# A change to a kernel

A Trainium2 kernel in raw Bass. Each change is traced through the code before it is run; then its result is given, and at the end why.

## The inputs

From the reference program:

~~~python
kernel_name = 'mk_decoder_postln_d1_seqx_r8_b4dd00'
~~~

The reference program's inputs, by name, type and shape:

~~~text
x: float32 [4, 256, 256]
ctx_1024: float32 [4, 256, 128]
L0_attn_wq: float32 [2048, 256]
L0_attn_wk: float32 [2048, 256]
L0_attn_wv: float32 [2048, 256]
L0_attn_wo: float32 [256, 2048]
L0_attn_q_norm_w: float32 [128]
L0_attn_k_norm_w: float32 [128]
L0_attn_rope_cos: float32 [256, 64]
L0_attn_rope_sin: float32 [256, 64]
L0_xattn_in_proj_w: float32 [256, 128]
L0_xattn_conv_w: float32 [256, 4]
L0_xattn_conv_b: float32 [256]
L0_xattn_x_proj_w: float32 [40, 256]
L0_xattn_dt_proj_w: float32 [256, 8]
L0_xattn_dt_proj_b: float32 [256]
L0_xattn_A_log: float32 [256, 16]
L0_xattn_D: float32 [256]
L0_ffn_gate_kernel: float32 [256, 8]
L0_ffn_wi_0: float32 [8, 256, 256]
L0_ffn_wi_1: float32 [8, 256, 256]
L0_ffn_wo: float32 [8, 256, 256]
~~~

## The kernel

This version passes the check below. Parts that the changes do not touch are left out, as marked.

~~~python
from contextlib import ExitStack
import numpy as np
import concourse.bass as bass
from concourse import mybir
ALU = mybir.AluOpType
ACT = mybir.ActivationFunctionType
F32 = mybir.dt.float32
F32R = mybir.dt.float32r
I32 = mybir.dt.int32
ds = bass.ds
P = 128
B, T, D = 4, 256, 256
N = B * T
NT = T // P
KD = D // P
HEADS, DH = 16, 128
G = 4
GROUPS = HEADS // G
GW = G * DH
DM, DI, DS, DC, DR = 128, 256, 16, 4, 8
NC = DI // P
E, M = 8, 256
KM = M // P
CAP = 50.0
RMS_EPS, LN_EPS = 1e-6, 1e-5
CAP_SCALE = DH ** -0.5 / CAP
MAGIC = float(0x5F3759DF)
HI, LO = 0, 1
K, Q, V = 0, 1, 2
FILLS = [(K, 0), (Q, 0), (K, 1), (Q, 1), (V, 0), (V, 1)]
NF = len(FILLS)
K_TURN, O_TURN, Q_TURN, Y_TURN, TURNS, EVACS, FIRST = 0, 2, 4, 6, 7, 6, 4
NEWTON = 3
CHAIN = 3 + 3 * NEWTON
def build(nc, xT, x, wkqv, woT, qw, kw, cosT, sinT, ctxT, in_projT, channels, x_projT,
          dt_projT, gate, experts, out):
    with ExitStack() as ctx:
        def sb(name, shape, dt=F32):
            return ctx.enter_context(nc.sbuf_tensor(name, shape, dt))
        def sem(name):
            return ctx.enter_context(nc.semaphore(name))
        bank = [ctx.enter_context(nc.psum_tensor(f"bank{i}", [P, 512], F32)) for i in range(8)]
# ... lines 43 to 66 left out
        rz = sb("rz", [P, 2, NT])
# ... lines 68 to 76 left out
        cb_s, db_s, dsk_s = chan[:, :, 0], chan[:, :, 1], chan[:, :, 2]
        cw_s, al_s = chan[:, :, 3:3 + DC], chan[:, :, 3 + DC:3 + DC + DS]
        a_s = sb("a_s", [P, NC, DS])
        u_s = sb("u_s", [P, NC, N])
        delta = sb("delta", [P, NC, N])
        du = sb("du", [P, NC, N])
        y_m = sb("y_m", [P, NC, N])
# ... lines 84 to 99 left out
        cwt = sb("cwt", [P, B * NT, E])
        m1 = sb("m1", [P, B * NT])
        m2 = sb("m2", [P, B * NT])
        mr = sb("mr", [P, B * NT])
        w1 = sb("w1", [P, B * NT])
        w2 = sb("w2", [P, B * NT])
        h_odd = sb("h_odd", [P, 2, KM, 512], F32R)
        xT_raw = [o_s[:, :, :].rearrange("p t n -> p (t n)"), oT[:, :, :].rearrange("p h t -> p (h t)")]
        xd_s = pT[:, :, :].rearrange("p a b -> p (a b)")[:, 0:N]
        one_p = xn[:, :, :, :].rearrange("p b t d -> p (b t d)").rearrange("p (c n) -> p c n", c=NC)
        wq_raw = wraw[:, :].rearrange("p (x k n) -> p x k n", x=3, k=KD)
        wq_hl = whl[:, :, :].rearrange("p h (x k n) -> p h x k n", x=3, k=KD)
        wf_raw = wraw[:, :].rearrange("p (s m k n) -> p s m k n", s=2, m=3, k=KD)
# ... lines 113 to 122 left out
        s_wraw = [sem(f"raw_loaded{x}") for x in range(3)]
        s_xn = sem("xn_loaded")
        s_eraw = [sem(f"expert_loaded{p}") for p in range(2)]
        s_const, s_ones = sem("constants_made"), sem("ones_made")
        s_inproj, s_conv, s_u, s_xdbl, s_xds, s_xdhi, s_xdhl = (sem(n) for n in (
            "inproj_done", "conv_tap", "u_ready", "xdbl_done", "xdbl_copied", "xdbl_high", "xdbl_split"))
        s_dt, s_z, s_e, s_w, s_ln, s_drop, s_log1p, s_delta = (sem(n) for n in (
            "dt_done", "z_read", "exp_of_z", "one_plus", "ln_done", "dropped", "log1p_done", "delta_ready"))
        s_du, s_ready, s_tap0 = sem("du_ready"), sem("a_ready"), sem("conv_first_tap")
        s_xhi, s_xsplit, s_fac = sem("x_high"), sem("x_split"), sem("factors")
        s_whi, s_split = sem("w_high"), [sem(f"w_split{x}") for x in range(3)]
        s_proj, s_copied, s_squared, s_stat, s_scaled = (sem(n) for n in (
            "projected", "proj_copied", "squared", "norm_step", "q_scaled"))
        s_turned, s_evac, s_yadd, s_scores, s_tanh, s_exp, s_masked = (sem(n) for n in (
            "turned", "turn_copied", "y_added", "scored", "tanh_done", "exp_done", "masked"))
        s_pv, s_rz, s_onorm = sem("pv_done"), sem("z_inverted"), sem("o_normed")
        s_fcur, s_ystart = sem("score_factors"), sem("y_started")
        s_cur, s_bc, s_bcfree, s_dA, s_dbu, s_scan, s_ysum = (sem(n) for n in (
            "group_columns", "bc_spread", "bc_used", "dA_ready", "dbu_ready", "scanned", "y_summed"))
# ... lines 142 to 148 left out
        def bcast(ap, shape):
            return ap.broadcast_to(shape)
        @block.sync
        def _(sp):
# ... lines 153 to 168 left out
            with sp.Fori(0, GROUPS - 1) as i:
                for x_ in range(3):
                    sp.wait_ge(s_split[x_], i + 1)
                    src = wkqv[ds(i + 1, 1), x_].rearrange("o (k p) n -> p (o k) n", p=P)
                    sp.dma_start(wq_raw[:, x_], src).then_inc(s_wraw[x_], 16)
            sp.wait_ge(s_delta, 2)
            sp.dma_start(xn[:, :, :, :], x.rearrange("(b t p) d -> p b t d", p=P, t=NT)).then_inc(s_xn, 16)
            for x_ in range(3):
# ... lines 177 to 191 left out
        def _(pe):
            def three_pass(dst, pairs):
                for n, (s, m) in enumerate(pairs):
                    pe.matmul(dst, s[HI], m[HI], start=n == 0, stop=False)
                    pe.matmul(dst, s[HI], m[LO], start=False, stop=False)
                    last = pe.matmul(dst, s[LO], m[HI], start=False, stop=n == len(pairs) - 1)
                return last
            def fill(U, b, f, first_of_group=None):
                part, t = FILLS[f]
                if isinstance(U, int) and U == 0:
                    if f >= 2:
                        pe.wait_ge(s_copied, f - 1)
                else:
                    pe.wait_ge(s_copied, U * NF + (f - 1))
                if first_of_group is not None:
                    pe.wait_ge(s_split[part], first_of_group + 1)
                at = b * T + t * P
                pairs = [((xhl[:, HI, k, at:at + P], xhl[:, LO, k, at:at + P]),
                          (wq_hl[:, HI, part, k, :], wq_hl[:, LO, part, k, :])) for k in range(KD)]
                three_pass(proj[f % 2][:, :], pairs).then_inc(s_proj, 1)
            pe.wait_ge(s_inw, 16)
            for half in range(2):
                pe.wait_ge(s_ctx[half], 16)
                for c in range(NC):
                    pe.matmul(bank[2 + 2 * half + c][:, :], in_w[:, c * P:(c + 1) * P],
                              ctx_s[:, half * 512:(half + 1) * 512], start=True, stop=True).then_inc(s_inproj, 1)
            def x_dbl(half):
                pe.wait_ge(s_u, 2 * half + 2)
                pe.wait_ge(s_small, 16 * 2)
                for c in range(NC):
                    last = pe.matmul(bank[6 + half][:, :], xp_w[:, c, :], u_s[:, c, half * 512:(half + 1) * 512],
                                     start=c == 0, stop=c == NC - 1)
                last.then_inc(s_xdbl, 1)
            def dt(half):
                pe.wait_ge(s_xds, half + 1)
                for c in range(NC):
                    pe.matmul(bank[2 + 2 * half + c][:, :], dt_w[:, c * P:(c + 1) * P],
                              xd_s[:, half * 512:(half + 1) * 512], start=True, stop=True).then_inc(s_dt, 1)
            pe.wait_ge(s_xsplit, KD)
            fill(0, 0, 0, 0)
            x_dbl(0)
            dt(0)
            fill(0, 0, 1, 0)
            fill(0, 0, 2)
            fill(0, 0, 3)
            x_dbl(1)
            fill(0, 0, 4, 0)
            dt(1)
            fill(0, 0, 5)
            def turns(n, src):
                for h in range(G):
                    last = pe.transpose(turn[n % 2][:, h * P:(h + 1) * P], src[:, h * DH:(h + 1) * DH], ident[:, :])
                last.then_inc(s_turned, 1)
            def turn_k(V_, t, n):
                pe.wait_ge(s_copied, V_ * NF + (2 * t + 1))
                turns(n, qk[:, 2 * t])
            def turn_q(V_, t, n):
                pe.wait_ge(s_scaled, V_ * 2 + (t + 1))
                turns(n, qk[:, 2 * t + 1])
            def scores(U, h):
                if h == 0:
                    pe.wait_ge(s_evac, U * EVACS + FIRST)
                if h >= 2:
                    pe.wait_ge(s_tanh, U * 4 + (h - 1))
                pe.matmul(score[h % 2][:, 0:T], kT[:, h, 0:P], qT[:, h, :], start=True, stop=True)
                pe.matmul(score[h % 2][:, T:T + P], kT[:, h, P:T], qT[:, h, P:T],
                          start=True, stop=True).then_inc(s_scores, 1)
            def values(U, u, h):
                pe.wait_ge(s_masked, U * 4 + (h + 1))
                if h == 0:
                    pe.wait_ge(s_copied, U * NF + NF)
                else:
                    pe.wait_ge(s_onorm, U * 4 + h)
                W = DH + 1
                pe.matmul(pv_bank[:, 0:W], pT[:, h, 0:P], v_s[:, u % 2, 0, h, :], start=True, stop=True)
                pe.matmul(pv_bank[:, T:T + W], pT[:, h, P:2 * P], v_s[:, u % 2, 0, h, :], start=True, stop=False)
                pe.matmul(pv_bank[:, T:T + W], pT[:, h, 2 * P:3 * P], v_s[:, u % 2, 1, h, :],
                          start=False, stop=True).then_inc(s_pv, 1)
            def spread(U, i, u, j):
                if u == 0 and j == 0:
                    pe.wait_ge(s_cur, i + 1)
                pe.wait_ge(s_bcfree, U * 4 + (j + 1))
                for s in range(2):
                    one_hot = bcast(sel[:, s * G + j:s * G + j + 1], [P, P])
                    for part in (HI, LO):
                        last = pe.matmul(bc_bank[:, s * T:(s + 1) * T], one_hot, xd_hl[:, part, u * T:(u + 1) * T],
                                         start=part == HI, stop=part == LO)
                last.then_inc(s_bc, 1)
            def turn_o(U, t, n):
                if t == 0:
                    pe.wait_ge(s_onorm, U * 4 + G)
                turns(n, o_s[:, t])
            def project_out(i, n):
                for t in range(NT):
                    for h in range(G):
                        w = wo_s[:, ds(i * G + h, 1), :].rearrange("p o n -> p (o n)")
                        last = pe.matmul(turn[n % 2][:, t * D:(t + 1) * D], oT[:, h, t * P:(t + 1) * P], w,
                                         start=h == 0, stop=h == G - 1)
                last.then_inc(s_turned, 1)
            def unit(i, u, after, after2):
                U = i * B + u
                first, second = (i + 1 if u == B - 1 else None), (i + 1 if u == B - 2 else None)
                n0 = TURNS * u
                evacs = U * EVACS + FIRST
                def ahead(f):
                    if f >= 2 and after:
                        fill(U + 1, (u + 1) % B, f, first if f == 4 else None)
                    if f < 2 and after2:
                        if f == 0 and u == 0:
                            pe.wait_ge(s_xsplit, 2 * KD)
                        fill(U + 2, (u + 2) % B, f, second)
                spread(U, i, u, 0)
                scores(U, 0)
                scores(U, 1)
                ahead(2)
                scores(U, 2)
                values(U, u, 0)
                ahead(3)
                spread(U, i, u, 1)
                scores(U, 3)
                values(U, u, 1)
                ahead(4)
                values(U, u, 2)
                if after:
                    pe.wait_ge(s_evac, evacs)
                    turn_k(U + 1, 0, n0 + K_TURN)
                    pe.wait_ge(s_yadd, U + 1)
                    turn_k(U + 1, 1, n0 + K_TURN + 1)
                ahead(5)
                values(U, u, 3)
                spread(U, i, u, 2)
                ahead(0)
                if after:
                    pe.wait_ge(s_evac, evacs + (K_TURN + 1))
                    turn_o(U, 0, n0 + O_TURN)
                    pe.wait_ge(s_evac, evacs + (K_TURN + 2))
                    turn_o(U, 1, n0 + O_TURN + 1)
                else:
                    turn_o(U, 0, n0)
                    pe.wait_ge(s_yadd, U + 1)
                    turn_o(U, 1, n0 + 1)
                ahead(1)
                if after:
                    for t in range(NT):
                        pe.wait_ge(s_evac, evacs + (O_TURN + t + 1))
                        turn_q(U + 1, t, n0 + Q_TURN + t)
                spread(U, i, u, 3)
                if after:
                    pe.wait_ge(s_evac, evacs + (Q_TURN + 1))
                    project_out(i, n0 + Y_TURN)
                else:
                    pe.wait_ge(s_evac, evacs + 2)
                    project_out(i, n0 + 2)
# ... lines 345 to 382 left out
            def hidden(S, e, slot, half):
                if half == 0:
                    pe.wait_ge(s_esplit, e + 1)
                for m in range(KM):
                    if not (isinstance(S, int) and S == 0):
                        pe.wait_ge(s_h, S * 2 + (m - 1))
                    for w, s_done in ((0, s_h0), (1, s_h1)):
                        pairs = [((wf_hl[:, HI, slot, w, k, m * P:(m + 1) * P], wf_hl[:, LO, slot, w, k, m * P:(m + 1) * P]),
                                  (xhl[:, HI, k, half * 512:(half + 1) * 512], xhl[:, LO, k, half * 512:(half + 1) * 512]))
                                 for k in range(KD)]
                        three_pass(bank[2 * m + w][:, :], pairs).then_inc(s_done, 1)
            def down(S, slot, par):
                pe.wait_ge(s_hlo, S * 2 + 2)
                for r in range(2):
                    pe.wait_ge(s_outfree, S * 2 + (r + 1))
                    for t in range(2):
                        at = (2 * r + t) * P
                        pairs = [((h_hl[par][:, HI, m, at:at + P], h_hl[par][:, LO, m, at:at + P]),
                                  (wf_hl[:, HI, slot, 2, m, :], wf_hl[:, LO, slot, 2, m, :])) for m in range(KM)]
                        last = three_pass(bank[4 + r][:, t * D:(t + 1) * D], pairs)
                    last.then_inc(s_out, 1)
            pe.wait_ge(s_x2hl, B)
            hidden(0, 0, 0, 0)
            def experts_pair(i, last_pair):
                for q in range(4):
                    S = i * 4 + q
                    if not (last_pair and q == 3):
                        nq = (q + 1) % 4
                        e = i * 2 + ((q + 1) // 2)
                        hidden(S + 1, e, nq // 2, nq % 2)
                    down(S, q // 2, q % 2)
# ... lines 414 to 417 left out
        def _(act):
            def copy_proj(U, par, f):
                part, t = FILLS[f]
                act.wait_ge(s_proj, U * NF + (f + 1))
                if part == V:
                    act.activation(v_s[:, par, t, :, 0:DH], proj[f % 2][:, :].rearrange("p (h d) -> p h d", h=G),
                                   ACT.Copy).then_inc(s_copied, 1)
                else:
                    if not (isinstance(U, int) and U == 0):
                        act.wait_ge(s_squared, U * 4 + (f - 3))
                    act.activation(qk[:, f, :], proj[f % 2][:, :], ACT.Copy).then_inc(s_copied, 1)
            for k in range(KD):
                act.dma_start(xT_raw[k], xT[k * P:(k + 1) * P, :]).then_inc(s_x, 16)
            for x_ in range(3):
                act.dma_start(wq_raw[:, x_], wkqv[0, x_].rearrange("(k p) n -> p k n", p=P)).then_inc(s_wraw[x_], 16)
            def high_x(half):
                for k in range(KD):
                    act.activation(xhl[:, HI, k, half * 512:(half + 1) * 512], xT_raw[k][:, half * 512:(half + 1) * 512],
                                   ACT.Copy).then_inc(s_xhi, 1)
            def high_w(part):
                act.wait_ge(s_wraw[part], 16)
                act.activation(wq_hl[:, HI, part], wq_raw[:, part], ACT.Copy).then_inc(s_whi, 1)
            def silu_u(half):
                for c in range(NC):
                    act.wait_ge(s_conv, half * (DC - 1) * NC + (DC - 2) * NC + c + 1)
                    act.activation(u_s[:, c, half * 512:(half + 1) * 512], y_m[:, c, half * 512:(half + 1) * 512],
                                   ACT.Silu, bias=cb_s[:, c:c + 1]).then_inc(s_u, 1)
            def copy_xdbl(half):
                act.wait_ge(s_xdbl, half + 1)
                act.activation(xd_s[:, half * 512:(half + 1) * 512], bank[6 + half][:, :], ACT.Copy).then_inc(s_xds, 1)
            def read_z(half):
                at = slice(half * 512, (half + 1) * 512)
                for c in range(NC):
                    z = bank[2 + 2 * half + c][:, :]
                    act.wait_ge(s_dt, 2 * half + c + 1)
                    act.activation(du[:, c, at], z, ACT.Abs, bias=db_s[:, c:c + 1])
                    last = act.activation(y_m[:, c, at], z, ACT.Relu, bias=db_s[:, c:c + 1])
                last.then_inc(s_z, 1)
            def exp_z(half):
                at = slice(half * 512, (half + 1) * 512)
                act.wait_ge(s_z, half + 1)
                act.activation(delta[:, :, at], du[:, :, at], ACT.Exp, scale=-1.0).then_inc(s_e, 1)
            def ln_z(half):
                at = slice(half * 512, (half + 1) * 512)
                act.wait_ge(s_w, half + 1)
                act.wait_ge(s_e, half + 1)
                act.activation(du[:, :, at], one_p[:, :, at], ACT.Ln).then_inc(s_ln, 1)
            def first_tap(half):
                for c in range(NC):
                    act.wait_ge(s_inproj, 2 * half + c + 1)
                    act.activation(y_m[:, c, half * 512:(half + 1) * 512], bank[2 + 2 * half + c][:, :], ACT.Copy,
                                   scale=cw_s[:, c, DC - 1:DC]).then_inc(s_tap0, 1)
            act.wait_ge(s_chan, 16)
            first_tap(0)
            act.wait_ge(s_x, 16 * KD)
            high_x(0)
            high_w(K)
            first_tap(1)
            high_w(Q)
            high_x(1)
            high_w(V)
            silu_u(0)
            copy_proj(0, 0, 0)
            copy_xdbl(0)
            read_z(0)
            silu_u(1)
            copy_proj(0, 0, 1)
            exp_z(0)
            act.activation(a_s[:, :, :], al_s[:, :, :], ACT.Exp).then_inc(s_ready, 1)
            copy_proj(0, 0, 2)
            copy_proj(0, 0, 3)
            copy_xdbl(1)
            ln_z(0)
            copy_proj(0, 0, 4)
            read_z(1)
            exp_z(1)
            copy_proj(0, 0, 5)
            def turned(n, count):
                act.wait_ge(s_turned, count + 1)
                return turn[n % 2][:, :].rearrange("p (h t) -> p h t", h=G)
            def copy_turned(dst, t, n, count):
                act.activation(dst[:, :, t * P:(t + 1) * P], turned(n, count), ACT.Copy).then_inc(s_evac, 1)
            def copy_k(t, n, count):
                src = turned(n, count)
                for h in range(G):
                    last = act.activation(kT[:, h, t * P:(t + 1) * P], src[:, h, :], ACT.Copy, scale=f_cur[:, h:h + 1])
                last.then_inc(s_evac, 1)
            def softcap(U, u, h):
                act.wait_ge(s_scores, U * 4 + (h + 1))
                act.activation(pT[:, h, 0:T], score[h % 2][:, 0:T], ACT.Tanh, scale=rs[:, u % 2, 0, h:h + 1])
                act.activation(pT[:, h, T:T + P], score[h % 2][:, T:T + P], ACT.Tanh,
                               scale=rs[:, u % 2, 2, h:h + 1]).then_inc(s_tanh, 1)
            def exps(U, h):
                act.wait_ge(s_tanh, U * 4 + (h + 1))
                act.activation(pT[:, h, :], pT[:, h, :], ACT.Exp, scale=CAP).then_inc(s_exp, 1)
            def decay(U, u, j):
                if u == 2 and j == 0:
                    act.wait_ge(s_delta, 2)
                act.wait_ge(s_scan, U * 4 + (j + 1))
                for c in range(NC):
                    last = act.activation(dA[:, j % 2, c, :], delta[:, c, u * T:(u + 1) * T], ACT.Exp,
                                          scale=a_cur[:, c, j:j + 1])
                last.then_inc(s_dA, 1)
            def unit(i, u, after, after2):
                U = i * B + u
                n0, count = TURNS * u, U * TURNS + FIRST
                def ahead(f):
                    if f >= 2 and after:
                        copy_proj(U + 1, (u + 1) % 2, f)
                    if f < 2 and after2:
                        copy_proj(U + 2, u % 2, f)
                softcap(U, u, 0)
                exps(U, 0)
                softcap(U, u, 1)
                exps(U, 1)
                ahead(2)
                softcap(U, u, 2)
                exps(U, 2)
                ahead(3)
                decay(U, u, 1)
                softcap(U, u, 3)
                exps(U, 3)
                ahead(4)
                if after:
                    if u == B - 1:
                        act.wait_ge(s_fcur, i + 2)
                    copy_k(0, n0 + K_TURN, count + K_TURN)
                    copy_k(1, n0 + K_TURN + 1, count + (K_TURN + 1))
                decay(U, u, 2)
                ahead(5)
                decay(U, u, 3)
                ahead(0)
                for t in range(NT):
                    k = (O_TURN if after else 0) + t
                    copy_turned(oT, t, n0 + k, count + k)
                if after:
                    for t in range(NT):
                        copy_turned(qT, t, n0 + Q_TURN + t, count + (Q_TURN + t))
                ahead(1)
                if after:
                    if u == B - 1:
                        act.wait_ge(s_cur, i + 2)
                    decay(U + 1, (u + 1) % B, 0)
            act.wait_ge(s_fcur, 1)
            for t in range(NT):
                copy_k(t, t, t)
            ln_z(1)
            copy_proj(1, 1, 0)
            for t in range(NT):
                copy_turned(qT, t, t, NT + t)
            copy_proj(1, 1, 1)
            act.wait_ge(s_delta, 1)
            act.wait_ge(s_cur, 1)
            decay(0, 0, 0)
# ... lines 572 to 576 left out
            for b in range(B):
                act.wait_ge(s_mid, b + 1)
                act.activation(tanh_s[:, b], y_acc[:, b], ACT.Tanh, scale=0.5).then_inc(s_tanh, 1)
            for b in range(B):
                act.wait_ge(s_x2T, b + 1)
                act.activation(x2T[:, :, b * T:(b + 1) * T], bank[b % 4][:, :].rearrange("p (k t) -> p k t", k=KD),
                               ACT.Copy).then_inc(s_x2c, 1)
            act.wait_ge(s_ge, 1)
            act.activation(w1[:, :], m2[:, :], ACT.Exp).then_inc(s_ge, 1)
            def silu(S, m):
                act.wait_ge(s_h0, S * 2 + (m + 1))
                act.activation(sg[:, m, :], bank[2 * m][:, :], ACT.Silu).then_inc(s_sg, 1)
            def high(S, par, m):
                act.wait_ge(s_h, S * 2 + (m + 1))
                act.activation(h_hl[par][:, HI, m, :], h32[:, par, m, :], ACT.Copy).then_inc(s_hhi, 1)
            def step(S, par):
                silu(S, 0)
                silu(S, 1)
                high(S, par, 0)
                high(S, par, 1)
# ... lines 597 to 600 left out
        def _(dve):
            dve.memset(xp_w[:, :, :], 0.0)
            dve.memset(dt_w[:, :], 0.0).then_inc(s_zeroed, 1)
            dve.memset(rz[:, :, :], 0.0).then_inc(s_scan, 2)
            dve.wait_ge(s_chan, 16)
            for half in range(2):
                for tap in range(1, DC):
                    for c in range(NC):
# ... lines 609 to 612 left out
                        if tap == 1:
                            dve.wait_ge(s_tap0, n + 1)
                        else:
                            dve.wait_ge(s_conv, half * (DC - 1) * NC + (tap - 2) * NC + c + 1)
                        dve.scalar_tensor_tensor(out=acc, in0=src, scalar=w, in1=acc, op0=ALU.mult,
                                                 op1=ALU.add).then_inc(s_conv, 1)
            def split_high(i, part):
                dve.wait_ge(s_wraw[part], i * 16 + 16)
                dve.tensor_copy(wq_hl[:, HI, part], wq_raw[:, part]).then_inc(s_whi, 1)
            def split(i, part):
                split_high(i, part)
                dve.wait_ge(s_whi, i * 3 + (part + 1))
                dve.tensor_tensor(wq_hl[:, LO, part], wq_raw[:, part], wq_hl[:, HI, part].bitcast(F32),
                                  ALU.subtract).then_inc(s_split[part], 1)
            dve.wait_ge(s_tab, 96)
            dve.tensor_tensor(cos_s[:, :], cos_s[:, :], cos_s[:, :], ALU.mult)
# ... lines 629 to 632 left out
            dve.tensor_scalar(f_s[:, :], f_s[:, :], norm_w[:, 0:1], norm_w[:, 1:2], ALU.mult, ALU.mult).then_inc(s_fac, 1)
            def squares_of(U, x_):
                dve.wait_ge(s_copied, U * NF + (x_ + 1))
                if not (isinstance(U, int) and U == 0 and x_ == 0):
                    dve.wait_ge(s_squared, U * 4 + x_)
                for h in range(G):
                    col = qk[:, x_, h * DH:(h + 1) * DH]
                    last = dve.tensor_tensor_reduce(squares[:, h * DH:(h + 1) * DH], col, col, 1.0, 0.0, ALU.mult, ALU.add, ss[:, x_, h:h + 1])
                last.then_inc(s_squared, 1)
# ... lines 642 to 655 left out
            def norm_factors(U, par):
                c2 = CAP_SCALE ** 2
                def first():
                    dve.wait_ge(s_squared, U * 4 + 4)
                    dve.tensor_scalar(nx[:, 1::2, :], ss[:, 1::2, :], 1.0 / DH, RMS_EPS, ALU.mult, ALU.add)
                    return dve.tensor_scalar(nx[:, 0::2, :], ss[:, 0::2, :], 1.0 / (DH * c2), RMS_EPS / c2, ALU.mult, ALU.add)
                return chain_steps(nx[:, :, :], ny[:, :, :], nt[:, :, :], first, rs[:, par], s_stat, U * CHAIN)
            def run(steps, n=CHAIN):
                for _ in range(n):
                    next(steps, None)
            def one_plus(half):
                at = slice(half * 512, (half + 1) * 512)
                dve.wait_ge(s_e, half + 1)
                dve.tensor_scalar(one_p[:, :, at], delta[:, :, at], 1.0, None, ALU.add).then_inc(s_w, 1)
            def make_delta(half):
                at = slice(half * 512, (half + 1) * 512)
                dve.wait_ge(s_ln, half + 1)
                for c in range(NC):
                    last = dve.scalar_tensor_tensor(out=one_p[:, c, at], in0=one_p[:, c, at], scalar=-1.0, in1=delta[:, c, at],
                                                    op0=ALU.add, op1=ALU.subtract)
                last.then_inc(s_drop, 1)
                yield
                dve.wait_ge(s_drop, half + 1)
                dve.tensor_tensor(du[:, :, at], du[:, :, at], one_p[:, :, at], ALU.subtract).then_inc(s_log1p, 1)
                yield
                dve.wait_ge(s_log1p, half + 1)
                dve.tensor_tensor(delta[:, :, at], du[:, :, at], y_m[:, :, at], ALU.add).then_inc(s_delta, 1)
                yield
                dve.wait_ge(s_delta, half + 1)
                dve.tensor_tensor(du[:, :, at], delta[:, :, at], u_s[:, :, at], ALU.mult).then_inc(s_du, 1)
                yield
            def split_xdbl(half):
                at = slice(half * 512, (half + 1) * 512)
                dve.wait_ge(s_xds, half + 1)
                dve.tensor_copy(xd_hl[:, HI, at], xd_s[:, at]).then_inc(s_xdhi, 1)
                dve.wait_ge(s_xdhi, half + 1)
                dve.tensor_tensor(xd_hl[:, LO, at], xd_s[:, at], xd_hl[:, HI, at].bitcast(F32), ALU.subtract).then_inc(s_xdhl, 1)
            nf0 = norm_factors(0, 0)
            d0, d1 = make_delta(0), make_delta(1)
            split_xdbl(0)
            squares_of(0, 0)
            one_plus(0)
            squares_of(0, 1)
            dve.wait_ge(s_ready, 1)
            dve.tensor_scalar(a_s[:, :, :], a_s[:, :, :], -1.0, None, ALU.mult).then_inc(s_ready, 1)
            squares_of(0, 2)
            squares_of(0, 3)
            run(nf0, 1)
            run(d0, 1)
            run(nf0, 1)
            run(d0, 1)
            run(nf0, 1)
            split_xdbl(1)
            run(nf0, 1)
            dve.memset(rz[:, :, :], 0.0).then_inc(s_bcfree, 1)
            run(nf0, 1)
            run(d0, 1)
            run(nf0, 1)
            one_plus(1)
            run(nf0, 1)
            run(d0, 1)
            run(nf0)
            dve.wait_ge(s_ready, 2)
            dve.wait_ge(s_const, 1)
            def group_columns(i):
                for s in range(2):
                    dve.tensor_scalar(sel[:, s * G:(s + 1) * G], ident[:, ds(i * G + (DR + s * DS), G)], 1.0, None, ALU.mult)
                dve.tensor_scalar(a_cur[:, :, :], a_s[:, :, ds(i * G, G)], 1.0, None, ALU.mult).then_inc(s_cur, 1)
            def bx(ap):
                return bcast(ap.rearrange("p (o t) -> p o t", o=1), [P, NC, T])
            def scan_in(U, u, j):
                dve.wait_ge(s_bc, U * 4 + (j + 1))
                dve.wait_ge(s_ysum, U * 4 + (j + 1))
                dve.tensor_tensor(hb[:, j % 2], du[:, :, u * T:(u + 1) * T], bx(bc_bank[:, 0:T]), ALU.mult).then_inc(s_dbu, 1)
            def scan(U, j):
                dve.wait_ge(s_dbu, U * 4 + (j + 1))
                dve.wait_ge(s_dA, U * 4 + (j + 1))
                for c in range(NC):
                    last = dve.tensor_tensor_scan(hb[:, j % 2, c, :], dA[:, j % 2, c, :], hb[:, j % 2, c, :], 0.0,
                                                  ALU.mult, ALU.add)
                last.then_inc(s_scan, 1)
            def scan_out(U, j):
                dve.wait_ge(s_scan, U * 4 + (j + 3))
                dve.tensor_tensor(hb[:, j % 2], hb[:, j % 2], bx(bc_bank[:, T:2 * T]), ALU.mult).then_inc(s_bcfree, 1)
            def invert_z(U, h):
                dve.wait_ge(s_pv, U * 4 + (h + 1))
                z = pv_bank[:, :].rearrange("p (t c) -> p t c", t=NT)[:, :, DH:DH + 1]
                dve.reciprocal(rz[:, h % 2, :].rearrange("p (t o) -> p t o", o=1), z).then_inc(s_rz, 1)
            def norm_o(U, h):
                dve.wait_ge(s_rz, U * 4 + (h + 1))
                o = pv_bank[:, :].rearrange("p (t c) -> p t c", t=NT)[:, :, 0:DH]
                dve.tensor_tensor(o_s[:, :, h * DH:(h + 1) * DH], o,
                                  bcast(rz[:, h % 2, :].rearrange("p (t o) -> p t o", o=1), [P, NT, DH]), ALU.mult).then_inc(s_onorm, 1)
            def unit(i, u, after, after2, splits):
                U = i * B + u
                nf = norm_factors(U + 1, (u + 1) % 2) if after else iter(())
                def ahead(f):
                    if f >= 2 and after:
                        squares_of(U + 1, f)
                    if f < 2 and after2:
                        squares_of(U + 2, f)
                def weights(part, at):
                    if splits and u == B - 2:
                        dve.wait_ge(s_copied, (U + 1) * NF + at)
                        if part == Q:
                            split(i + 1, part)
                        else:
                            split_high(i + 1, part)
                scan_in(U, u, 0)
                scan(U, 0)
                if splits and u == B - 1:
                    dve.wait_ge(s_evac, U * EVACS + FIRST)
                    dve.tensor_scalar(f_cur[:, :], f_s[:, ds(i * G + G, G)], 1.0, None, ALU.mult).then_inc(s_fcur, 1)
                scan_out(U, 0)
                invert_z(U, 0)
                ahead(2)
                norm_o(U, 0)
                weights(K, 3)
                ahead(3)
                invert_z(U, 1)
                run(nf, 1)
                norm_o(U, 1)
                run(nf, 1)
                scan_in(U, u, 1)
                run(nf, 1)
                scan(U, 1)
                run(nf, 1)
                invert_z(U, 2)
                run(nf, 1)
                norm_o(U, 2)
                scan_out(U, 1)
                run(nf, 5)
                invert_z(U, 3)
                run(nf, 1)
                norm_o(U, 3)
                weights(Q, 4)
                run(nf, 1)
                scan_in(U, u, 2)
                run(nf)
                scan(U, 2)
                scan_out(U, 2)
                ahead(0)
                scan_in(U, u, 3)
                scan(U, 3)
                if splits and u == B - 1:
                    group_columns(i + 1)
                scan_out(U, 3)
                weights(V, 6)
                ahead(1)
                n_y = TURNS * u + (Y_TURN if after else 2)
                dve.wait_ge(s_turned, U * TURNS + (FIRST + (Y_TURN if after else 2) + 1))
                dve.tensor_tensor(y_acc[:, u].rearrange("p t d -> p (t d)"), y_acc[:, u].rearrange("p t d -> p (t d)"),
                                  turn[n_y % 2][:, :], ALU.add).then_inc(s_yadd, 1)
            group_columns(0)
            dve.wait_ge(s_fac, 3)
            dve.tensor_scalar(f_cur[:, :], f_s[:, 0:G], 1.0, None, ALU.mult).then_inc(s_fcur, 1)
            squares_of(1, 0)
            run(d1, 4)
            for c in range(NC):
                last = dve.tensor_scalar(y_m[:, c, 512:N], u_s[:, c, 512:N], dsk_s[:, c:c + 1], None, ALU.mult)
            last.then_inc(s_ystart, 1)
            squares_of(1, 1)
            dve.wait_ge(s_du, 2)
            with dve.Fori(0, GROUPS - 1) as i:
                for u in range(B):
                    unit(i, u, True, True, True)
            for u in range(B):
                unit(GROUPS - 1, u, u < B - 1, u < B - 2, False)
            own = [0]
            def mark(ins):
                own[0] += 1
                ins.then_inc(s_own, 1)
            def seen():
                dve.wait_ge(s_own, own[0])
            def inverse_std(lo, hi):
                n = slice(lo, hi)
                at = own[0]
                steps = chain_steps(lx[:, n], ln_r[:, n], lt[:, n],
                                    lambda: dve.tensor_scalar(lx[:, n], mv[:, n, 1], LN_EPS, None, ALU.add),
                                    ln_r[:, n], s_own, at)
                run(steps)
                own[0] += CHAIN
            def layer_norm(buf, tiles):
                for n in tiles:
                    last = dve.bn_stats(bn[:, n, :], buf[:, n // NT, n % NT, :])
                mark(last)
                seen()
                for n in tiles:
                    last = dve.bn_aggr(mv[:, n, :], bn[:, n, :])
                mark(last)
                seen()
                inverse_std(tiles[0], tiles[-1] + 1)
                seen()
            def normalise(buf, n):
                t = buf[:, n // NT, n % NT, :]
                return dve.tensor_scalar(t, t, mv[:, n, 0:1], ln_r[:, n:n + 1], ALU.subtract, ALU.mult)
# ... lines 852 to 859 left out
            for b in range(B):
                normalise(y_acc, 2 * b)
                normalise(y_acc, 2 * b + 1).then_inc(s_mid, 1)
            dve.wait_ge(s_ysum, GROUPS * B * 4 + 2)
            for b in range(B):
                dve.wait_ge(s_tanh, GROUPS * B * 4 + b + 1)
# ... lines 866 to 885 left out
            def split_expert(e_plus, p, times):
                dve.wait_ge(s_eraw[p], times * 16)
                dve.tensor_copy(wf_hl[:, HI, p], wf_raw[:, p]).then_inc(s_ehi, 1)
                dve.wait_ge(s_ehi, e_plus)
                dve.tensor_tensor(wf_hl[:, LO, p], wf_raw[:, p], wf_hl[:, HI, p].bitcast(F32), ALU.subtract).then_inc(s_esplit, 1)
# ... lines 891 to 896 left out
            NTL = B * NT
            def wide(col):
                return bcast(col[:, :].rearrange("p (n o) -> p n o", o=1), [P, NTL, E])
            rank_w = bcast(rank[:, :].rearrange("p (o e) -> p o e", o=1), [P, NTL, E])
            AX = mybir.AxisListType.X
            def do(ins):
                mark(ins)
                seen()
# ... lines 905 to 926 left out
            def make_h(S, par, m):
                dve.wait_ge(s_sg, S * 2 + (m + 1))
                dve.wait_ge(s_h1, S * 2 + (m + 1))
                dve.tensor_tensor(h32[:, par, m, :], sg[:, m, :], bank[2 * m + 1][:, :], ALU.mult).then_inc(s_h, 1)
            def low(S, par, m):
                dve.wait_ge(s_hhi, S * 2 + (m + 1))
                dve.tensor_tensor(h_hl[par][:, LO, m, :], h32[:, par, m, :], h_hl[par][:, HI, m, :].bitcast(F32),
                                  ALU.subtract).then_inc(s_hlo, 1)
            def add_out(S, half, e):
                for r in range(2):
                    dve.wait_ge(s_out, S * 2 + (r + 1))
                    for t in range(2):
                        n = half * 4 + 2 * r + t
                        acc = xn[:, n // NT, n % NT, :]
                        w = cwt[:, n, ds(e, 1)]
                        last = dve.scalar_tensor_tensor(out=acc, in0=bank[4 + r][:, t * D:(t + 1) * D], scalar=w, in1=acc,
                                                        op0=ALU.mult, op1=ALU.add)
                    last.then_inc(s_outfree, 1)
            def make(S, par):
                make_h(S, par, 0)
                make_h(S, par, 1)
                low(S, par, 0)
                low(S, par, 1)
            make(0, 0)
            def experts_pair(i, last_pair):
                for q in range(4):
                    S = i * 4 + q
                    if not (last_pair and q == 3):
                        make(S + 1, (q + 1) % 2)
                    add_out(S, q % 2, i * 2 + q // 2)
                    if q % 2 == 1 and not last_pair:
                        p = q // 2
                        split_expert(i * 2 + (3 + p), p, i + 2)
# ... lines 960 to 971 left out
        def _(pool):
            pool.memset(y_acc[:, :, :, :], 0.0).then_inc(s_yadd, 1)
            pool.memset(ident[:, :], 0.0)
            pool.memset(causal[:, :], 1.0)
            pool.memset(v_s[:, :, :, :, DH:DH + 1], 1.0).then_inc(s_ones, 1)
            pool.wait_ge(s_ones, 1)
            pool.affine_select(out=causal[:, :], in_=causal[:, :], compare_op=ALU.is_ge, fill=0.0, base=0,
                               pattern=[[1, P]], channel_multiplier=-1)
            pool.affine_select(out=ident[:, :], in_=ident[:, :], compare_op=ALU.not_equal, fill=1.0, base=0,
                               pattern=[[-1, P]], channel_multiplier=1).then_inc(s_const, 1)
            pool.wait_ge(s_const, 1)
            def scale_q(U, par, t):
                pool.wait_ge(s_stat, U * CHAIN + CHAIN)
                q = qk[:, 2 * t + 1, :].rearrange("p (h d) -> p h d", h=G)
                f = rs[:, par, 2 * t + 1, :].rearrange("p (h o) -> p h o", o=1)
                pool.tensor_tensor(q, q, bcast(f, [P, G, DH]), ALU.mult).then_inc(s_scaled, 1)
            def mask(U, h):
                pool.wait_ge(s_exp, U * 4 + (h + 1))
                d = pT[:, h, :].rearrange("p (k t) -> p k t", k=3)[:, 0:3:2, :]
                pool.tensor_tensor(d, d, bcast(causal[:, :].rearrange("p (o t) -> p o t", o=1), [P, 2, P]),
                                   ALU.mult).then_inc(s_masked, 1)
            def sum_y(U, u, j):
                pool.wait_ge(s_bcfree, U * 4 + (j + 2))
                pool.wait_ge(s_ysum, U * 4 + (j + 2))
                if u == 2 and j == 0:
                    pool.wait_ge(s_ystart, 1)
                y = y_m[:, :, u * T:(u + 1) * T]
                pool.tensor_tensor(y, y, hb[:, j % 2], ALU.add).then_inc(s_ysum, 1)
            def split_low(i, part):
                pool.wait_ge(s_whi, i * 3 + (part + 1))
                pool.tensor_tensor(wq_hl[:, LO, part], wq_raw[:, part], wq_hl[:, HI, part].bitcast(F32),
                                   ALU.subtract).then_inc(s_split[part], 1)
            def low_x(half):
                for k in range(KD):
                    at = slice(half * 512, (half + 1) * 512)
                    pool.wait_ge(s_xhi, KD * half + k + 1)
                    pool.tensor_tensor(xhl[:, LO, k, at], xT_raw[k][:, at], xhl[:, HI, k, at].bitcast(F32),
                                       ALU.subtract).then_inc(s_xsplit, 1)
            low_x(0)
            split_low(0, K)
            split_low(0, Q)
            split_low(0, V)
            low_x(1)
            scale_q(0, 0, 0)
            scale_q(0, 0, 1)
            pool.wait_ge(s_delta, 1)
            for c in range(NC):
                last = pool.tensor_scalar(y_m[:, c, 0:512], u_s[:, c, 0:512], dsk_s[:, c:c + 1], None, ALU.mult)
            last.then_inc(s_ysum, 2)
            def unit(i, u, more, splits):
                U = i * B + u
                mask(U, 0)
                mask(U, 1)
                sum_y(U, u, 0)
                mask(U, 2)
                mask(U, 3)
                if splits and u == B - 2:
                    split_low(i + 1, K)
                sum_y(U, u, 1)
                if more:
                    scale_q(U + 1, (u + 1) % 2, 0)
                    scale_q(U + 1, (u + 1) % 2, 1)
                sum_y(U, u, 2)
                sum_y(U, u, 3)
                if splits and u == B - 2:
                    split_low(i + 1, V)
# ... lines 1038 to 1042 left out
def kernel(**inputs):
# ... lines 1044 to 1047 left out
    def grouped(w, permute):
        w = w.reshape(GROUPS, G, DH, D)
        if permute:
            w = w[:, :, halves, :]
        return w.transpose(0, 3, 1, 2).reshape(GROUPS, D, GW)
# ... lines 1053 to 1073 left out
    for name, v in arrays.items():
        v = np.ascontiguousarray(v)
        feeds[f"in_{name}"] = v
        args.append(nc.dram_tensor(f"in_{name}", v.shape, mybir.dt.from_np(v.dtype), kind="ExternalInput").ap())
    out = nc.dram_tensor("out", (N, D), F32, kind="ExternalOutput").ap()
# ... lines 1079 to 1082 left out
~~~

## The check

Each version is built for the chip and then run in the instruction-level simulator with its race detector on. The run must end, and the outputs must be finite and agree with the reference within bounds. A version can fail by a data race, a semaphore race, a deadlock, NaN or inf, wrong values, a read of memory that it has not written, or a refusal by the build. The simulator fills memory that was never written with NaN and refuses most reads of bytes that still belong to an earlier tile. The race detector takes semaphore waits and drains, with what follows from them, as order. Queue order serves between TensorE's matmuls and transposes, except in the row-tile case below; on another engine it does not order a compute instruction's write after an earlier compute instruction's read, whatever the distance. It also counts as data races, when nothing orders them, two engines on one PSUM bank and 32-partition quadrant, reads included; two matmuls from different row tiles of one tiling mode into one bank and quadrant; and two Pool instructions in which different Q7 cores both read or both write the same 16 partitions, the cores being counted from each operand's start partition. A wait on an engine's compute instruction covers its earlier compute instructions. Most reads of SBUF or PSUM bytes last written under another tensor's name are refused, padding included.

## Change 1, to the kernel above

~~~diff
--- before.py
+++ after.py
@@ -103,6 +103,7 @@
         mr = sb("mr", [P, B * NT])
         w1 = sb("w1", [P, B * NT])
         w2 = sb("w2", [P, B * NT])
+        pool_mark = sb("pool_mark", [P, 1])
         h_odd = sb("h_odd", [P, 2, KM, 512], F32R)
         xT_raw = [o_s[:, :, :].rearrange("p t n -> p (t n)"), oT[:, :, :].rearrange("p h t -> p (h t)")]
         xd_s = pT[:, :, :].rearrange("p a b -> p (a b)")[:, 0:N]
@@ -230,13 +231,13 @@
             pe.wait_ge(s_xsplit, KD)
             fill(0, 0, 0, 0)
             x_dbl(0)
+            x_dbl(1)
+            fill(0, 0, 1, 0)
             dt(0)
-            fill(0, 0, 1, 0)
             fill(0, 0, 2)
+            dt(1)
             fill(0, 0, 3)
-            x_dbl(1)
             fill(0, 0, 4, 0)
-            dt(1)
             fill(0, 0, 5)
             def turns(n, src):
                 for h in range(G):
@@ -462,36 +463,38 @@
                 act.wait_ge(s_w, half + 1)
                 act.wait_ge(s_e, half + 1)
                 act.activation(du[:, :, at], one_p[:, :, at], ACT.Ln).then_inc(s_ln, 1)
-            def first_tap(half):
-                for c in range(NC):
-                    act.wait_ge(s_inproj, 2 * half + c + 1)
-                    act.activation(y_m[:, c, half * 512:(half + 1) * 512], bank[2 + 2 * half + c][:, :], ACT.Copy,
-                                   scale=cw_s[:, c, DC - 1:DC]).then_inc(s_tap0, 1)
+            def first_tap(half, c):
+                act.wait_ge(s_inproj, 2 * half + c + 1)
+                act.activation(y_m[:, c, half * 512:(half + 1) * 512], bank[2 + 2 * half + c][:, :], ACT.Copy,
+                               scale=cw_s[:, c, DC - 1:DC]).then_inc(s_tap0, 1)
             act.wait_ge(s_chan, 16)
-            first_tap(0)
+            first_tap(0, 0)
             act.wait_ge(s_x, 16 * KD)
             high_x(0)
+            first_tap(0, 1)
             high_w(K)
-            first_tap(1)
+            for c in range(NC):
+                first_tap(1, c)
             high_w(Q)
+            silu_u(0)
             high_x(1)
             high_w(V)
-            silu_u(0)
             copy_proj(0, 0, 0)
+            silu_u(1)
             copy_xdbl(0)
+            copy_xdbl(1)
+            copy_proj(0, 0, 1)
             read_z(0)
-            silu_u(1)
-            copy_proj(0, 0, 1)
+            copy_proj(0, 0, 2)
             exp_z(0)
             act.activation(a_s[:, :, :], al_s[:, :, :], ACT.Exp).then_inc(s_ready, 1)
-            copy_proj(0, 0, 2)
             copy_proj(0, 0, 3)
-            copy_xdbl(1)
-            ln_z(0)
+            read_z(1)
             copy_proj(0, 0, 4)
-            read_z(1)
             exp_z(1)
             copy_proj(0, 0, 5)
+            ln_z(0)
+            ln_z(1)
             def turned(n, count):
                 act.wait_ge(s_turned, count + 1)
                 return turn[n % 2][:, :].rearrange("p (h t) -> p h t", h=G)
@@ -561,7 +564,6 @@
             act.wait_ge(s_fcur, 1)
             for t in range(NT):
                 copy_k(t, t, t)
-            ln_z(1)
             copy_proj(1, 1, 0)
             for t in range(NT):
                 copy_turned(qT, t, t, NT + t)
@@ -675,15 +677,24 @@
                                                     op0=ALU.add, op1=ALU.subtract)
                 last.then_inc(s_drop, 1)
                 yield
-                dve.wait_ge(s_drop, half + 1)
-                dve.tensor_tensor(du[:, :, at], du[:, :, at], one_p[:, :, at], ALU.subtract).then_inc(s_log1p, 1)
-                yield
+                if half == 0:
+                    dve.wait_ge(s_drop, 1)
+                    dve.tensor_tensor(du[:, :, at], du[:, :, at], one_p[:, :, at], ALU.subtract).then_inc(s_log1p, 1)
+                    yield
                 dve.wait_ge(s_log1p, half + 1)
                 dve.tensor_tensor(delta[:, :, at], du[:, :, at], y_m[:, :, at], ALU.add).then_inc(s_delta, 1)
                 yield
-                dve.wait_ge(s_delta, half + 1)
+                if half == 1:
+                    return
+                dve.wait_ge(s_delta, 1)
                 dve.tensor_tensor(du[:, :, at], delta[:, :, at], u_s[:, :, at], ALU.mult).then_inc(s_du, 1)
                 yield
+            def start_y(half):
+                at = slice(half * 512, (half + 1) * 512)
+                dve.wait_ge(s_delta, half + 1)
+                for c in range(NC):
+                    last = dve.tensor_scalar(y_m[:, c, at], u_s[:, c, at], dsk_s[:, c:c + 1], None, ALU.mult)
+                last.then_inc(s_ystart, 1)
             def split_xdbl(half):
                 at = slice(half * 512, (half + 1) * 512)
                 dve.wait_ge(s_xds, half + 1)
@@ -691,32 +702,6 @@
                 dve.wait_ge(s_xdhi, half + 1)
                 dve.tensor_tensor(xd_hl[:, LO, at], xd_s[:, at], xd_hl[:, HI, at].bitcast(F32), ALU.subtract).then_inc(s_xdhl, 1)
             nf0 = norm_factors(0, 0)
-            d0, d1 = make_delta(0), make_delta(1)
-            split_xdbl(0)
-            squares_of(0, 0)
-            one_plus(0)
-            squares_of(0, 1)
-            dve.wait_ge(s_ready, 1)
-            dve.tensor_scalar(a_s[:, :, :], a_s[:, :, :], -1.0, None, ALU.mult).then_inc(s_ready, 1)
-            squares_of(0, 2)
-            squares_of(0, 3)
-            run(nf0, 1)
-            run(d0, 1)
-            run(nf0, 1)
-            run(d0, 1)
-            run(nf0, 1)
-            split_xdbl(1)
-            run(nf0, 1)
-            dve.memset(rz[:, :, :], 0.0).then_inc(s_bcfree, 1)
-            run(nf0, 1)
-            run(d0, 1)
-            run(nf0, 1)
-            one_plus(1)
-            run(nf0, 1)
-            run(d0, 1)
-            run(nf0)
-            dve.wait_ge(s_ready, 2)
-            dve.wait_ge(s_const, 1)
             def group_columns(i):
                 for s in range(2):
                     dve.tensor_scalar(sel[:, s * G:(s + 1) * G], ident[:, ds(i * G + (DR + s * DS), G)], 1.0, None, ALU.mult)
@@ -724,6 +709,8 @@
             def bx(ap):
                 return bcast(ap.rearrange("p (o t) -> p o t", o=1), [P, NC, T])
             def scan_in(U, u, j):
+                if u == 2 and j == 0:
+                    dve.wait_ge(s_du, 2)
                 dve.wait_ge(s_bc, U * 4 + (j + 1))
                 dve.wait_ge(s_ysum, U * 4 + (j + 1))
                 dve.tensor_tensor(hb[:, j % 2], du[:, :, u * T:(u + 1) * T], bx(bc_bank[:, 0:T]), ALU.mult).then_inc(s_dbu, 1)
@@ -806,16 +793,37 @@
                 dve.wait_ge(s_turned, U * TURNS + (FIRST + (Y_TURN if after else 2) + 1))
                 dve.tensor_tensor(y_acc[:, u].rearrange("p t d -> p (t d)"), y_acc[:, u].rearrange("p t d -> p (t d)"),
                                   turn[n_y % 2][:, :], ALU.add).then_inc(s_yadd, 1)
-            group_columns(0)
             dve.wait_ge(s_fac, 3)
             dve.tensor_scalar(f_cur[:, :], f_s[:, 0:G], 1.0, None, ALU.mult).then_inc(s_fcur, 1)
+            d0, d1 = make_delta(0), make_delta(1)
+            squares_of(0, 0)
+            split_xdbl(0)
+            split_xdbl(1)
+            dve.memset(rz[:, :, :], 0.0).then_inc(s_bcfree, 1)
+            squares_of(0, 1)
+            squares_of(0, 2)
+            one_plus(0)
+            dve.wait_ge(s_ready, 1)
+            dve.tensor_scalar(a_s[:, :, :], a_s[:, :, :], -1.0, None, ALU.mult).then_inc(s_ready, 1)
+            squares_of(0, 3)
+            run(nf0, 7)
+            one_plus(1)
+            run(nf0, 1)
+            dve.wait_ge(s_ready, 2)
+            dve.wait_ge(s_const, 1)
+            group_columns(0)
+            run(nf0, 2)
+            run(d0, 1)
+            run(nf0)
+            run(d1, 1)
+            run(d0, 1)
             squares_of(1, 0)
-            run(d1, 4)
-            for c in range(NC):
-                last = dve.tensor_scalar(y_m[:, c, 512:N], u_s[:, c, 512:N], dsk_s[:, c:c + 1], None, ALU.mult)
-            last.then_inc(s_ystart, 1)
+            run(d0, 1)
+            start_y(0)
+            run(d0, 1)
+            run(d1, 1)
+            start_y(1)
             squares_of(1, 1)
-            dve.wait_ge(s_du, 2)
             with dve.Fori(0, GROUPS - 1) as i:
                 for u in range(B):
                     unit(i, u, True, True, True)
@@ -993,8 +1001,8 @@
             def sum_y(U, u, j):
                 pool.wait_ge(s_bcfree, U * 4 + (j + 2))
                 pool.wait_ge(s_ysum, U * 4 + (j + 2))
-                if u == 2 and j == 0:
-                    pool.wait_ge(s_ystart, 1)
+                if u % 2 == 0 and j == 0:
+                    pool.wait_ge(s_ystart, u // 2 + 1)
                 y = y_m[:, :, u * T:(u + 1) * T]
                 pool.tensor_tensor(y, y, hb[:, j % 2], ALU.add).then_inc(s_ysum, 1)
             def split_low(i, part):
@@ -1014,10 +1022,12 @@
             low_x(1)
             scale_q(0, 0, 0)
             scale_q(0, 0, 1)
-            pool.wait_ge(s_delta, 1)
-            for c in range(NC):
-                last = pool.tensor_scalar(y_m[:, c, 0:512], u_s[:, c, 0:512], dsk_s[:, c:c + 1], None, ALU.mult)
-            last.then_inc(s_ysum, 2)
+            at = slice(512, N)
+            pool.wait_ge(s_drop, 2)
+            pool.tensor_tensor(du[:, :, at], du[:, :, at], one_p[:, :, at], ALU.subtract).then_inc(s_log1p, 1)
+            pool.memset(pool_mark[:, :], 0.0).then_inc(s_ysum, 2)
+            pool.wait_ge(s_delta, 2)
+            pool.tensor_tensor(du[:, :, at], delta[:, :, at], u_s[:, :, at], ALU.mult).then_inc(s_du, 1)
             def unit(i, u, more, splits):
                 U = i * B + u
                 mask(U, 0)
~~~

### Trace

1. The hunks in order.
 - New SBUF tensor `pool_mark` [P, 1].
 - PE prologue: `x_dbl(1)` moves next to `x_dbl(0)`; `dt(0)` and `dt(1)` move between fills. Banks 2 to 7, with s_u, s_xds, s_dt.
 - ACT: `first_tap(half, c)` is called per c; `silu_u`, `copy_xdbl`, `read_z`, `exp_z`, `ln_z` are reordered, and `ln_z(1)` moves ahead of `copy_k`.
 - `make_delta`: for half 1 the log1p subtraction and the final du product leave DVE, and the generator ends after delta. `start_y(half)` is new.
 - DVE prologue is rewritten and the global wait s_du >= 2 goes; `scan_in` waits s_du >= 2 at u == 2, j == 0.
 - Pool `sum_y` waits s_ystart 1 or 2 at u = 0 or 2.
 - Pool prologue: waits s_drop 2, subtracts on du half 1 (s_log1p +1), memsets `pool_mark` (s_ysum +2), waits s_delta 2, makes du half 1 (s_du +1).

2. `pool_mark`: who reads it? Nobody; it is written once. It costs 4 bytes plus padding per partition. The memset carries only `.then_inc(s_ysum, 2)`, replacing the y_m increment of 2.

3. PE and ACT as a possible cycle. PE: fill 0, x_dbl(0) (s_u 2), x_dbl(1) (s_u 4), fill 1, dt(0) (s_xds 1), fill 2 (s_copied 1), dt(1) (s_xds 2), fill 3 (s_copied 2), fill 4 (s_copied 3), fill 5 (s_copied 4). ACT: silu_u(0), high_x(1), high_w(V), copy 0 (s_proj 1), silu_u(1), copy_xdbl(0), copy_xdbl(1), copy 1, read_z(0), copy 2, exp_z(0), a_s, copy 3, read_z(1), copy 4, exp_z(1), copy 5, ln_z(0), ln_z(1). Copy 0 needs only fill 0, and silu_u(1) frees x_dbl(1). Copy 1 needs fill 1, which no later ACT instruction gates. read_z(1) needs s_dt 4, which dt(1) gives after s_xds 2. No cycle here.

4. y_m reuse on ACT: `read_z(half)` writes the Relu where `silu_u(half)` read. The wait s_dt comes from dt(half), which waited s_xds half+1, incremented by a copy after silu_u(half) on ACT. A wait on a compute instruction covers that engine's earlier compute instructions, so this is ordered. Banks 2 to 5 are rewritten by dt after first_tap has read them; s_u follows s_conv, which follows s_tap0.

5. DVE prologue against ACT. `one_plus(0)` waits s_e 1, reached after copy 2; the preceding `squares_of(0, 2)` needs only s_copied 3. `squares_of(0, 3)` needs s_copied 4. `one_plus(1)` needs s_e 2, which needs nothing from DVE still to come. ln_z(0) and ln_z(1) need s_w 1 and 2, both issued. `run(d0, 1)` waits s_ln 1, available. `f_cur` is made before and released by s_fcur 1. No hang found. The body of chain_steps is left out, so its step contents are not judged.

6. xd_s lies in pT. Could softcap write over it before `split_xdbl` has read it? Softcap waits s_scores, scores waits s_evac 4, the q copies need s_scaled, and `scale_q` waits s_stat 12, which follows both splits on DVE. Closed. For `spread`, `s_bcfree` 1 is on the rz memset behind both splits, so it covers xd_hl.

7. The DVE order of the delta work, from the printed calls: `run(d0, 1)` gives drop half 0, s_drop = 1. After `run(nf0)`, `run(d1, 1)` gives drop half 1, s_drop = 2. `run(d0, 1)` issues the half 0 subtraction with `.then_inc(s_log1p, 1)`. `squares_of(1, 0)`. `run(d0, 1)` waits `s_log1p, half + 1` = 1 and makes delta half 0 from du half 0. Then `start_y(0)`, `run(d0, 1)` du half 0, `run(d1, 1)` waits s_log1p 2, `start_y(1)`.

8. Who increments s_log1p? DVE once for half 0 and Pool once for half 1. Pool's one waits only `s_drop, 2` after the two scale_q, and s_drop = 2 comes from an instruction issued before DVE's half 0 subtraction. So is Pool's increment ordered after DVE's? Pool's prior waits on DVE are s_stat 12 and s_drop 2, both fed by DVE instructions ahead of that subtraction. Nothing orders the two.

9. Is DVE's wait of 1 then ambiguous? Either increment can bring s_log1p from 0 to 1. If Pool's lands first, the wait passes without telling anything of DVE's own subtraction on du[:, :, 0:512], which delta half 0 reads. Does anything in between cover that write? `squares_of(1, 0)` waits s_copied 7, from ACT copy_proj(1, 1, 0), and s_squared 4, from `squares_of(0, 3)`. Neither follows from the half 0 subtraction. The Trainium skill's VectorE page says the DRAIN does not make a same-engine read-after-write safe, so queue order does not rescue it. The wait can be met by different increments: a semaphore race, with a data race behind it if Pool is first. In the passing version DVE alone incremented s_log1p, one half after the other.

10. The other shared semaphore, s_du: DVE +1 for half 0, Pool +1 for half 1. Its only printed wait is s_du >= 2, needing both, so no ambiguity. `scan_in(0, 0, 0)` reads du half 0; `start_y(1)` waited s_delta 2, incremented on DVE after the half 0 product, so that write is covered.

11. s_delta: only DVE increments it, half 0 then half 1. `start_y(0)` waits 1 before overwriting the y_m that delta read. Pool's du product waits s_delta 2, which follows delta half 1's read of du. The xn DMA waits s_delta 2; delta half 1 waited s_log1p 2, which needs Pool's read of one_p as well. Ordered.

12. s_ysum: `pool_mark` gives 2, then sum_y adds on Pool. sum_y(0, 0, 0) waits s_ystart 1, from `start_y(0)`; u = 2 waits s_ystart 2. Later groups pass those at once with y_m long made. No fault there.

13. Weighing: the s_log1p >= 1 wait is reachable by two unordered increments on every schedule, as a matter of order and not of timing. In a run where DVE happens to be first, the data would be right and only the semaphore race is seen; the accompanying data race needs Pool to be first. The forecast is a semaphore race on s_log1p.

Verdict before the run: it fails with a semaphore race (chance of passing: 5 in 100).

### Result

The version failed with a semaphore race.

~~~text
SemaphoreRace: DVE (I-3020) waits for semaphore $130 log1p_done >= 1, which can be met by DVE (I-3012) (incremented it to 1) and also by Pool (I-4693) (incremented it to 2): on hardware the wait may pass after either.
~~~

## Trying a fix

Steps 8 and 9 found it: I-3012 is DVE's half 0 subtraction, I-4693 Pool's half 1 subtraction, and I-3020 the half 0 delta's wait for 1. Pool's increment must follow DVE's, so Pool has to wait for s_log1p 1 first.

~~~diff
--- before.py
+++ after.py
@@ -1025,4 +1025,5 @@
             at = slice(512, N)
             pool.wait_ge(s_drop, 2)
+            pool.wait_ge(s_log1p, 1)
             pool.tensor_tensor(du[:, :, at], du[:, :, at], one_p[:, :, at], ALU.subtract).then_inc(s_log1p, 1)
             pool.memset(pool_mark[:, :], 0.0).then_inc(s_ysum, 2)
~~~

Only DVE can now bring s_log1p to 1, and Pool's increment comes after it, so the wait for 1 always covers the half 0 subtraction. DVE issues that subtraction before its first wait for 2, so the new wait closes no cycle. The s_du wait needs both increments, and s_ystart has one incrementing engine. The remaining risk is a fault in the left-out lines that this race hid. Chance of passing: 88 in 100.

The patched version passed the check.

The pass confirms that ordering Pool's increment after DVE's cures the race, and that no other fault was hidden from the check; the patched version was not run on a chip. "Pool's increment must follow DVE's" holds only while one semaphore is shared: one per half would also do. The patch gives up the overlap of the two subtractions, which work on disjoint halves. Pool keeps both its steps.

## Why change 1 failed

The deciding rule is in the message: a wait that either increment may satisfy proves neither. An increment that the wait did not count is safe when it is ordered after the wait, or after the increments that the wait counted. Before the change DVE made both increments of `s_log1p`, half 0 first, which supplied the second order.

On a chip, Pool landing first would let delta half 0 read `du` without proof that the subtraction had finished. The VectorE page says the DRAIN does not make such a read safe. It also measured that one intervening DVE op removes the stale read, and the four reduces of `squares_of(1, 0)` lie between. Actual damage is therefore unclear, and not run.

The trace in hindsight. Step 8 decided it, and step 9 drew the ambiguous wait of 1, which the message confirms. The recount agrees with both: `squares_of(1, 0)` waits s_copied 7 and s_squared 4, and CHAIN is 12.

Step 9 leaves out the measured effect of an intervening DVE op, given above, which weakens its data race as a forecast for the chip. The failing run reported the semaphore race alone, and in the patched version the wait of 1 follows DVE's subtraction, so that data race is closed as well. Step 5 left the body of chain_steps unjudged, and the finding does not rest on it.

To carry over. When the later step of a per-half sequence moves to another engine but keeps its counting semaphore, check that the new engine's increment is ordered after the old engine's earlier one, or after the wait that counts it; if neither holds and either increment can meet the lower-valued wait, that wait no longer names its producer.
